# A change to a kernel

A Trainium2 kernel in Tile for eight cores. Each change is traced through the code before it is run; then its result is given, and at the end why.

## The inputs

From the reference program:

~~~python
kernel_name = 'mk_seq_postln_d1_jaxref_r8_0b10b1'
~~~

The reference program's inputs, by name, type and shape, before any split over the cores:

~~~text
L0_attn_x: bfloat16 [4, 1024, 128]
L0_attn_W_qkv: bfloat16 [128, 3072]
L0_attn_W_f: bfloat16 [64, 64]
L0_attn_b_f: bfloat16 [64]
L0_attn_W_out: bfloat16 [1024, 128]
L0_attn_b_out: bfloat16 [128]
L0_ffn_W_exp: bfloat16 [128, 512]
L0_ffn_b_exp: bfloat16 [512]
L0_ffn_up_weights: bfloat16 [9, 256, 2, 2]
L0_ffn_up_bias: bfloat16 [512]
L0_ffn_down_weights: bfloat16 [9, 256, 2, 2]
L0_ffn_W_con: bfloat16 [512, 128]
L0_ffn_b_con: bfloat16 [128]
L0_ffn_down_bias: bfloat16 [128]
~~~

## The kernel

This version passes the check below. Lines that stand in the diff are not repeated here, as marked.

~~~python
# ... lines 1 to 3 stand in the diff
from concourse.kernels.custom_comms.operand import DstId, remote_transfer
BF = mybir.dt.bfloat16
F32 = mybir.dt.float32
ACT = mybir.ActivationFunctionType
OP = mybir.AluOpType
GROUP = [list(range(8))]
K_ON_ACT = (1, 4, 7)
def input_shard_spec():
    return {
        "L0_attn_x": (("core_a", "core_b"), None, None),
        "L0_attn_W_out": ("hbm", None),
    }
def _phys(arm, rank):
    lg = arm.logical - arm.logical % 8 + rank
    return logical_to_physical_core_id(lg, arm.node_id_4 & 1, trn_type="TRN2")
def _send(cc, arm, rank, sem, src, dst):
    ph = _phys(arm, rank)
    pa = PhysicalAddress.from_phys(ph)
    mask = get_dma_mask_from_physical(arm.pa.phys, ph)
    cc.remote_dma_fused([remote_transfer(dst_ids=[DstId(rid=pa.rid, pnc=pa.pnc)], dma_engine_mask=mask,
                                         remote_sem=sem.sem, src=src, dst=dst)])
def _incs(arm, src_ranks):
    return sum(bin(get_dma_mask_from_physical(_phys(arm, s), arm.pa.phys)).count("1") for s in src_ranks)
def bc(ap, axis, n):
    ap = ap.unsqueeze(axis)
# ... lines 29 to 248 stand in the diff
            with nc.allow_low_precision(reason="elementwise reciprocal feeding a bf16 matmul"):
                nc.vector.reciprocal(out=rc[:], in_=bc(ne[:], 1, 4))
            rp = mm_bank(BF)
# ... lines 252 to 307 stand in the diff
                nc.gpsimd.tensor_tensor(out=t7[i][:], in0=bc(pv[:, :, i, :], 2, 2), in1=w7v[:, :, :, i, :], op=OP.mult)
            nc.gpsimd.tensor_tensor(out=t7[0][:], in0=t7[0][:], in1=t7[1][:], op=OP.add)
# ... lines 310 to 315 stand in the diff
        vb = T([128, 64], BF, "vb")
        for i in range(4):
            nc.gpsimd.tensor_scalar(out=vj[i][:], in0=wc[:, i, :], scalar1=cI[:, i % 2, i // 2:i // 2 + 1], scalar2=None, op0=OP.mult)
# ... lines 319 to 391 stand in the diff
~~~

## The check

Each version is built for the chip and then run in the instruction-level simulator with its race detector on. The run must end, and the outputs must be finite and agree with the reference within bounds. A version can fail by a data race, a semaphore race, a deadlock, NaN or inf, wrong values, a read of memory that it has not written, or a refusal by the build. The simulator fills memory that was never written with NaN and refuses most reads of bytes that still belong to an earlier tile. Tile gives a tile its slot at its first write; tiles of one tag take their slots in the order in which the code first writes them, while other ready work may be reordered; a deadlock over slots is found when the kernel is built.

## Change 1, to the kernel above

~~~diff
--- before.py
+++ after.py
@@ -1,3 +1,4 @@
+import ml_dtypes
 import numpy as np
 from concourse import bass, mybir
 from concourse.libnrt import PhysicalAddress, get_dma_mask_from_physical, logical_to_physical_core_id
@@ -29,220 +30,241 @@
     shape = list(ap.shape)
     shape[axis] = n
     return ap.broadcast_to(shape)
-def butterfly_stage(eng, new, cur, tmp, w, s, transposed):
-    cv = cur.rearrange("p (n b s) -> p n b s", b=2, s=s)
-    wv = w.rearrange("p (n s r c) -> p n s r c", s=s, r=2, c=2)
-    sel = [wv[:, :, :, 0, :], wv[:, :, :, 1, :]] if transposed else [wv[:, :, :, :, 0], wv[:, :, :, :, 1]]
-    nv = new.rearrange("p (n b s) -> p n b s", b=2, s=s)
-    tv = tmp.rearrange("p (n b s) -> p n b s", b=2, s=s)
-    for dst, half in ((nv, 0), (tv, 1)):
-        eng.tensor_tensor(out=dst, in0=bc(cv[:, :, half, :], 2, 2), in1=sel[half].rearrange("p n s o -> p n o s"), op=OP.mult)
-    eng.tensor_tensor(out=new, in0=new, in1=tmp, op=OP.add)
 def kernel(tc, ins, outs):
     nc = tc.nc
+    with tc.sbuf_pool(name="sb", bufs=1) as pool, tc.sbuf_pool(name="wk", bufs=2) as wk, \
+            tc.psum_pool(name="ps", bufs=1) as ps, tc.manual_schedule():
+        _body(tc, nc, ins, outs, pool, wk, ps)
+def _body(tc, nc, ins, outs, pool, wk, ps):
     x, out = ins["L0_attn_x"], outs[0]
     wqkv = ins["L0_attn_W_qkv"]
     up, dn = ins["L0_ffn_up_weights"], ins["L0_ffn_down_weights"]
-    with tc.sbuf_pool(name="sb", bufs=1) as pool, tc.sbuf_pool(name="wk", bufs=2) as wk, \
-            tc.psum_pool(name="ps", bufs=1) as ps:
-        def T(shape, dt, name):
-            return pool.tile(shape, dt, name=name)
-        def mm_bank(dt=F32):
-            return ps.tile([128, 512] if dt == F32 else [128, 1024], dt, name="mm", tag="mm", bufs=5)
-        idf = T([128, 128], F32, "idf")
-        ident = T([128, 128], BF, "ident")
-        ones = T([128, 128], BF, "ones")
-        warm = T([128, 512], BF, "warm")
-        bdf = T([128, 128], BF, "bdf")
-        kvbd = T([128, 4, 128], BF, "kvbd")
-        nc.vector.memset(warm[:], 0.5)
-        nc.vector.memset(ones[:], 1.0)
-        nc.vector.memset(bdf[:], 0.0)
-        nc.vector.memset(kvbd[:], 0.0)
-        nc.gpsimd.memset(idf[:], 1.0)
-        nc.gpsimd.affine_select(out=idf[:], in_=idf[:], compare_op=OP.is_equal, fill=0.0, base=0,
-                                pattern=[[-1, 128]], channel_multiplier=1)
-        nc.vector.tensor_copy(ident[:], idf[:])
-        pid = nc.sync.partition_id()
-        hb = pid % 2
-        J = pid // 2
-        xs = T([128, 2, 4, 128], BF, "xs")
-        xv = x[0].rearrange("(h p j) c -> h p j c", h=2, p=128)
-        wq = T([128, 3, 512], BF, "wq")
-        wv_ = wqkv[:, :].rearrange("c (t f) -> c t f", t=3)
-        nc.scalar.dma_start(out=bdf[0:64, 0:64], in_=ins["L0_attn_W_f"][:, :])
-        nc.scalar.dma_start(out=bdf[64:128, 64:128], in_=ins["L0_attn_W_f"][:, :])
-        nc.sync.dma_start(out=wq[:, 1], in_=wv_[:, 1, bass.ds(hb * 512, 512)])
-        nc.sync.dma_start(out=xs[:, 0], in_=xv[bass.ds(hb, 1)])
-        nc.sync.dma_start(out=xs[:, 1], in_=xv[bass.ds(1 - hb, 1)])
-        nc.sync.dma_start(out=wq[:, 0], in_=wv_[:, 0, bass.ds(hb * 512, 512)])
-        nc.sync.dma_start(out=wq[:, 2], in_=wv_[:, 2, bass.ds(hb * 512, 512)])
-        bfb = T([128, 64], BF, "bfb")
-        nc.scalar.dma_start(out=bfb[:], in_=ins["L0_attn_b_f"][:].partition_broadcast(128))
-        bqc = T([128, 1], BF, "bqc")
-        nc.scalar.dma_start(out=bqc[0:64], in_=ins["L0_attn_b_f"][:].unsqueeze(1), allow_slow_non_contiguous=True)
-        nc.scalar.dma_start(out=bqc[64:128], in_=ins["L0_attn_b_f"][:].unsqueeze(1), allow_slow_non_contiguous=True)
-        wo = T([128, 4, 128], BF, "wo")
-        nc.sync.dma_start(out=wo[:], in_=ins["L0_attn_W_out"][:, :].rearrange("(a p) c -> p a c", p=128))
-        wu = T([64, 7, 256], BF, "wu")
-        upv = up[:, :, :, :].rearrange("k (j p) r c -> j k (p r c)", j=4)
+    def T(shape, dt, name):
+        return pool.tile(shape, dt, name=name)
+    def mm_bank(dt=F32):
+        return ps.tile([128, 512] if dt == F32 else [128, 1024], dt, name="mm", tag="mm", bufs=5)
+    def const(arr, name):
+        return nc.inline_tensor(np.ascontiguousarray(arr.astype(ml_dtypes.bfloat16)), name=name)
+    xs = T([128, 2, 4, 128], BF, "xs")
+    xv = x[0].rearrange("(h p j) c -> h p j c", h=2, p=128)
+    bfv = ins["L0_attn_b_f"]
+    wfl = T([128, 64], BF, "wfl")
+    bfb = T([128, 64], BF, "bfb")
+    bqc = T([128, 1], BF, "bqc")
+    for h in range(2):
+        nc.scalar.dma_start(out=xs[:, h], in_=xv[h])
+    nc.scalar.dma_start(out=wfl[:], in_=bc(ins["L0_attn_W_f"][:, :], 0, 2))
+    nc.scalar.dma_start(out=bfb[:], in_=bfv[:].partition_broadcast(128))
+    nc.scalar.dma_start(out=bqc[:], in_=bc(bfv[:].unsqueeze(1), 0, 2), allow_slow_non_contiguous=True)
+    pid = nc.sync.partition_id()
+    hb = pid % 2
+    J = pid // 2
+    wq = T([128, 3, 512], BF, "wq")
+    wv_ = wqkv[:, :].rearrange("c (t f) -> c t f", t=3)
+    nc.sync.dma_start(out=wq[:, 1], in_=wv_[:, 1, bass.ds(hb * 512, 512)])
+    nc.sync.dma_start(out=wq[:, 0], in_=wv_[:, 0, bass.ds(hb * 512, 512)])
+    ident = T([128, 128], BF, "ident")
+    nc.gpsimd.memset(ident[:], 1.0)
+    nc.gpsimd.affine_select(out=ident[:], in_=ident[:], compare_op=OP.is_equal, fill=0.0, base=0,
+                            pattern=[[-1, 128]], channel_multiplier=1)
+    mhalf = T([128, 1], F32, "mhalf")
+    nc.gpsimd.memset(mhalf[:], -0.5)
+    hm = T([128, 2], F32, "hm")
+    nc.gpsimd.memset(hm[:], 0.0)
+    nc.gpsimd.memset(hm[0:64, 0:1], 1.0)
+    nc.gpsimd.memset(hm[64:128, 1:2], 1.0)
+    warm = T([128, 512], BF, "warm")
+    ones = T([128, 128], BF, "ones")
+    bdf = T([128, 128], BF, "bdf")
+    kvbd = T([128, 4, 128], BF, "kvbd")
+    wu = T([128, 1008], BF, "wu")
+    wd = T([128, 508], BF, "wd")
+    nc.vector.memset(warm[:], 0.0)
+    nc.vector.memset(ones[:], 1.0)
+    nc.vector.memset(wu[:], 0.0)
+    nc.vector.memset(bdf[:], 0.0)
+    nc.vector.memset(wd[:], 0.0)
+    nc.vector.memset(kvbd[:], 0.0)
+    dummy = T([128, 1], F32, "dummy")
+    nc.scalar.activation(out=dummy[:], in_=ones[:, 0:1], func=ACT.Gelu)
+    def rows(k):
+        return 128 - (128 >> k), 64 >> k
+    gpid = nc.gpsimd.partition_id()
+    p0 = {4: 0, 5: (gpid % 2) * 16, 6: (gpid % 4) * 16}
+    ucol = {}
+    col = 0
+    for k in range(7):
+        s = 1 << k
+        r0, nr = rows(k)
+        w = min(s, 16) * 4
+        src = up[k].rearrange("(j n p) r c -> n j p (r c)", j=4, n=nr)
+        if k > 4:
+            src = src[:, :, bass.ds(p0[k], 16), :]
+        nc.gpsimd.dma_start(out=wu[r0:r0 + nr, col:col + 4 * w].rearrange("n (j f) -> n j f", j=4),
+                            in_=src.rearrange("n j p f -> n j (p f)"))
+        ucol[k] = col
+        col += 4 * w
+    w78u = T([128, 4, 16, 4], BF, "w78u")
+    nc.gpsimd.dma_start(out=w78u[:].rearrange("p n q f -> p n (q f)"),
+                        in_=up[7:9].rearrange("k (n p) r c -> (k n) p (r c)", n=2)[:, bass.ds(16 * gpid, 16)]
+                        .rearrange("n q f -> n (q f)").partition_broadcast(128))
+    ehc = np.zeros((128, 2, 128), np.float32)
+    for k in range(7):
+        for j in range(128):
+            ehc[rows(k)[0] + (j >> (k + 1)), (j >> k) & 1, j] = 1.0
+    eh = T([128, 2, 128], BF, "eh")
+    nc.sync.dma_start(out=eh[:], in_=const(ehc, "ehc")[:, :, :])
+    nc.sync.dma_start(out=wq[:, 2], in_=wv_[:, 2, bass.ds(hb * 512, 512)])
+    we = T([128, 512], BF, "we")
+    nc.sync.dma_start(out=we[:], in_=ins["L0_ffn_W_exp"][:, :])
+    selc = np.zeros((128, 4, 128), np.float32)
+    for a in range(4):
         for j in range(4):
-            nc.sync.dma_start(out=wu[16 * j:16 * j + 16], in_=upv[j, 0:7].partition_broadcast(16))
-        wd = T([128, 7, 256], BF, "wd")
-        dnv = dn[:, :, :, :].rearrange("k (j p) r c -> j k (p r c)", j=4)
-        nc.sync.dma_start(out=wd[:], in_=dnv[bass.ds(J, 1), 0:7].squeeze(0).partition_broadcast(128))
-        u0c = np.zeros((64, 240), np.float32)
-        for p in range(64):
-            u0c[p, 112 + p % 16] = 1.0
-        u0d = nc.inline_tensor(u0c, name="u0c")
-        u = [T([64, 128], F32, "u0"), T([64, 128], F32, "u1")]
-        nc.sync.dma_start(out=u[0][:], in_=u0d[:, bass.ds(112 - 16 * pid, 128)])
-        w7u = T([128, 2, 16, 4], BF, "w7u")
-        w8u = T([128, 2, 16, 4], BF, "w8u")
-        for dst, k in ((w7u, 7), (w8u, 8)):
-            src = up[k].rearrange("(n p) r c -> n p (r c)", n=2)[:, bass.ds(16 * pid, 16)]
-            nc.sync.dma_start(out=dst[:], in_=src.partition_broadcast(128))
-        w7d = T([128, 2], BF, "w7d")
-        w8d = T([128, 2, 2], BF, "w8d")
-        nc.sync.dma_start(out=w7d[:], in_=dn[7].rearrange("(n p) r c -> n c p r", n=2)[bass.ds(J // 2, 1), bass.ds(J % 2, 1)].squeeze(0).squeeze(0),
+            for b in range(2):
+                selc[32 * a + 8 * j + 2 * a + b, j, 64 * b:64 * b + 64] = 1.0
+    sel = T([128, 4, 128], BF, "sel")
+    nc.sync.dma_start(out=sel[:], in_=const(selc, "selc")[:, :, :])
+    wo = T([128, 4, 128], BF, "wo")
+    nc.sync.dma_start(out=wo[:], in_=ins["L0_attn_W_out"][:, :].rearrange("(a p) c -> p a c", p=128))
+    bex = T([128, 4], BF, "bex")
+    nc.sync.dma_start(out=bex[:], in_=ins["L0_ffn_b_exp"][:].rearrange("(j p) -> p j", p=128), allow_slow_non_contiguous=True)
+    for k in range(7):
+        r0, nr = rows(k)
+        c0 = 4 * ((1 << k) - 1)
+        nc.sync.dma_start(out=wd[r0:r0 + nr, c0:c0 + (4 << k)],
+                          in_=dn[k].rearrange("(j n p) r c -> j n (p r c)", j=4, n=nr)[bass.ds(J, 1)].squeeze(0))
+    w7d = T([128, 2], BF, "w7d")
+    w8d = T([128, 2, 2], BF, "w8d")
+    nc.sync.dma_start(out=w7d[:], in_=dn[7].rearrange("(n p) r c -> n c p r", n=2)[bass.ds(J // 2, 1), bass.ds(J % 2, 1)].squeeze(0).squeeze(0),
+                      allow_slow_non_contiguous=True)
+    for i in range(2):
+        nc.sync.dma_start(out=w8d[:, i], in_=dn[8].rearrange("(n p) r c -> c n p r", n=2)[bass.ds(J // 2, 1), i].squeeze(0),
                           allow_slow_non_contiguous=True)
-        for i in range(2):
-            nc.sync.dma_start(out=w8d[:, i], in_=dn[8].rearrange("(n p) r c -> c n p r", n=2)[bass.ds(J // 2, 1), i].squeeze(0),
-                              allow_slow_non_contiguous=True)
-        wc = T([128, 4, 64], BF, "wc")
-        nc.sync.dma_start(out=wc[:], in_=ins["L0_ffn_W_con"][:, :].rearrange("(i p) c -> p i c", p=128)[:, :, bass.ds(hb * 64, 64)])
-        we = T([128, 512], BF, "we")
-        nc.sync.dma_start(out=we[:], in_=ins["L0_ffn_W_exp"][:, :])
-        bex = T([128, 4], BF, "bex")
-        ubc = T([128, 4], BF, "ubc")
-        nc.sync.dma_start(out=bex[:], in_=ins["L0_ffn_b_exp"][:].rearrange("(j p) -> p j", p=128), allow_slow_non_contiguous=True)
-        nc.sync.dma_start(out=ubc[:], in_=ins["L0_ffn_up_bias"][:].rearrange("(j p) -> p j", p=128), allow_slow_non_contiguous=True)
-        brow = T([2, 128], BF, "brow")
-        bout = T([1, 128], BF, "bout")
-        nc.sync.dma_start(out=brow[0:1], in_=ins["L0_ffn_b_con"][:].unsqueeze(0))
-        nc.sync.dma_start(out=brow[1:2], in_=ins["L0_ffn_down_bias"][:].unsqueeze(0))
-        nc.sync.dma_start(out=bout[:], in_=ins["L0_attn_b_out"][:].unsqueeze(0))
-        selc = np.zeros((128, 4, 128), np.float32)
-        for a in range(4):
-            for j in range(4):
-                for b in range(2):
-                    selc[32 * a + 8 * j + 2 * a + b, j, 64 * b:64 * b + 64] = 1.0
-        cst = T([128, 4, 128], F32, "cst")
-        cstd = nc.inline_tensor(selc, name="selc")
-        nc.scalar.dma_start(out=cst[:], in_=cstd[:, :, :])
-        sel = T([128, 4, 128], BF, "sel")
-        nc.gpsimd.tensor_copy(sel[:], cst[:])
-        mhalf = T([128, 1], F32, "mhalf")
-        nc.gpsimd.memset(mhalf[:], -0.5)
-        hm = T([128, 2], F32, "hm")
-        nc.gpsimd.memset(hm[:], 0.0)
-        nc.gpsimd.memset(hm[0:64, 0:1], 1.0)
-        nc.gpsimd.memset(hm[64:128, 1:2], 1.0)
-        w1r = T([128, 8, 128], BF, "w1r")
-        w2r = T([128, 8, 64], BF, "w2r")
-        peer = T([128, 512], BF, "peer")
-        every = T([128, 8, 512], BF, "every")
-        nc.gpsimd.memset(every[:], 0.0)
-        wps = mm_bank()
-        for _ in range(6):
-            nc.tensor.matmul(wps[:], lhsT=ones[:], rhs=warm[:], start=True, stop=True)
-        negb = T([128, 64], BF, "negb")
-        nc.vector.tensor_scalar(out=negb[:], in0=bfb[:], scalar1=-1.0, scalar2=None, op0=OP.mult)
-        bb = T([128, 8, 64], BF, "bb")
-        nc.gpsimd.tensor_copy(bb[:], bc(bfb[:], 1, 8))
-        bq = T([128, 1], F32, "bq")
-        nc.vector.tensor_copy(bq[:], bqc[:])
+    wc = T([128, 4, 64], BF, "wc")
+    nc.sync.dma_start(out=wc[:], in_=ins["L0_ffn_W_con"][:, :].rearrange("(i p) c -> p i c", p=128)[:, :, bass.ds(hb * 64, 64)])
+    bout = T([1, 128], BF, "bout")
+    nc.sync.dma_start(out=bout[:], in_=ins["L0_attn_b_out"][:].unsqueeze(0))
+    ubc = T([128, 4], BF, "ubc")
+    nc.sync.dma_start(out=ubc[:], in_=ins["L0_ffn_up_bias"][:].rearrange("(j p) -> p j", p=128), allow_slow_non_contiguous=True)
+    brow = T([2, 128], BF, "brow")
+    nc.sync.dma_start(out=brow[0:1], in_=ins["L0_ffn_b_con"][:].unsqueeze(0))
+    nc.sync.dma_start(out=brow[1:2], in_=ins["L0_ffn_down_bias"][:].unsqueeze(0))
+    ppid = nc.tensor.partition_id()
+    hbp = ppid % 2
+    wps = mm_bank()
+    for _ in range(5):
+        nc.tensor.matmul(wps[:], lhsT=warm[:, 0:128], rhs=warm[:], start=True, stop=True)
+    nc.vector.tensor_copy(bdf[0:64, 0:64], wfl[0:64])
+    nc.vector.tensor_copy(bdf[64:128, 64:128], wfl[64:128])
+    negb = T([128, 64], BF, "negb")
+    nc.vector.tensor_scalar(out=negb[:], in0=bfb[:], scalar1=-1.0, scalar2=None, op0=OP.mult)
+    bb = T([128, 8, 64], BF, "bb")
+    nc.gpsimd.tensor_copy(bb[:], bc(bfb[:], 1, 8))
+    w1r = T([128, 8, 128], BF, "w1r")
+    w2r = T([128, 8, 64], BF, "w2r")
+    peer = T([128, 512], BF, "peer")
+    every = T([128, 8, 512], BF, "every")
+    with tc.collective(replica_groups=GROUP, shared_outs=[w1r[:], w2r[:], peer[:], every[:]], sems=5) as cc:
         xT = T([128, 8, 128], BF, "xT")
-        wf = [None, None]
-        def fold(t):
-            pt = mm_bank(BF)
-            for a in range(4):
-                nc.tensor.transpose(pt[:, a * 128:(a + 1) * 128], wq[:, t, a * 128:(a + 1) * 128], ident[:])
-            wt = T([128, 4, 128], BF, f"wt{t}")
-            nc.vector.tensor_copy(wt[:].rearrange("p a b -> p (a b)"), pt[:, 0:512])
-            pf = mm_bank()
-            for a in range(4):
-                nc.tensor.matmul(pf[:, a * 128:(a + 1) * 128], lhsT=wt[:, a, :], rhs=bdf[:], start=True, stop=True)
-            wf[t] = T([128, 512], BF, f"wf{t}")
-            nc.scalar.copy(wf[t][:], pf[:])
+        wf = [T([128, 512], BF, "wf0"), T([128, 512], BF, "wf1")]
         def xtrans(h):
             pt = mm_bank(BF)
             for j in range(4):
                 nc.tensor.transpose(pt[:, j * 128:(j + 1) * 128], xs[:, h, j, :], ident[:])
-            nc.scalar.copy(xT[:, 4 * h:4 * h + 4, :].rearrange("p a b -> p (a b)"), pt[:, 0:512])
+            nc.vector.tensor_copy(xT[:, 4 * h:4 * h + 4, :].rearrange("p a b -> p (a b)"), pt[:, 0:512])
+        wts = {}
+        def fold_a(t):
+            pt = mm_bank(BF)
+            for a in range(4):
+                nc.tensor.transpose(pt[:, a * 128:(a + 1) * 128], wq[:, t, a * 128:(a + 1) * 128], ident[:])
+            wts[t] = T([128, 4, 128], BF, f"wt{t}")
+            nc.vector.tensor_copy(wts[t][:].rearrange("p a b -> p (a b)"), pt[:, 0:512])
+        def fold_b(t):
+            pf = mm_bank()
+            for a in range(4):
+                nc.tensor.matmul(pf[:, a * 128:(a + 1) * 128], lhsT=wts[t][:, a, :], rhs=bdf[:], start=True, stop=True)
+            nc.scalar.copy(wf[t][:], pf[:])
         xtrans(0)
-        fold(1)
         xtrans(1)
+        fold_a(1)
+        bq = T([128, 1], F32, "bq")
+        nc.vector.tensor_copy(bq[:], bqc[:])
+        kb = T([128, 1], F32, "kb")
+        dve_tiles = [t for t in range(8) if t not in K_ON_ACT]
+        nc.vector.tensor_scalar(out=kb[:], in0=bq[:], scalar1=128.0 * len(dve_tiles), scalar2=None, op0=OP.mult)
+        fold_b(1)
         gT = ps.tile([128, 512], F32, name="gT", tag="acc", bufs=2)
         sm = ps.tile([128, 64], F32, name="sm", tag="sm", bufs=1)
         xflat = xs[:].rearrange("p h j c -> p (h j) c")
-        dve_tiles = [t for t in range(8) if t not in K_ON_ACT]
-        kts = []
-        first_small = True
-        for t in range(8):
+        kts = {}
+        def k_feat(t):
             pk = mm_bank()
             nc.tensor.matmul(pk[:], lhsT=xT[:, t, :], rhs=wf[1][:], start=True, stop=t not in K_ON_ACT)
-            kt = wk.tile([128, 512], BF, name="kt", tag="kt", bufs=3)
+            kt = wk.tile([128, 512], BF, name="kt", tag="kt", bufs=4)
             if t in K_ON_ACT:
                 nc.tensor.matmul(pk[:], lhsT=ones[0:1, :], rhs=bb[0:1].rearrange("p h d -> p (h d)"), start=False, stop=True)
                 nc.scalar.activation(out=kt[:], in_=pk[:], func=ACT.Relu)
             else:
                 nc.vector.tensor_tensor(out=kt[:].rearrange("p (h d) -> p h d", d=64), in0=pk[:].rearrange("p (h d) -> p h d", d=64),
                                         in1=bc(negb[:], 1, 8), op=OP.max)
+            kts[t] = kt
+        def k_acc(t):
+            kt = kts[t]
             nc.tensor.matmul(gT[:], lhsT=xflat[:, t, :], rhs=kt[:], start=t == 0, stop=t == 7)
             for a in range(4):
-                nc.tensor.matmul(sm[:, a:a + 1], lhsT=kt[:, a * 128:(a + 1) * 128], rhs=ones[:, 0:1], start=first_small,
+                nc.tensor.matmul(sm[:, a:a + 1], lhsT=kt[:, a * 128:(a + 1) * 128], rhs=ones[:, 0:1], start=t == 0 and a == 0,
                                  stop=t == 7, skip_group_check=True)
-                first_small = False
             if t in dve_tiles:
                 nc.tensor.matmul(sm[:, 4:5], lhsT=xflat[:, t, :], rhs=ones[:, 0:1], start=False, stop=t == dve_tiles[-1],
                                  skip_group_check=True)
-        fold(0)
+        qts = {}
+        def q_feat(h, a):
+            off = hbp * 4 if h == 0 else 4 - hbp * 4
+            pq = mm_bank()
+            nc.tensor.matmul(pq[:], lhsT=wf[0][:, a * 128:(a + 1) * 128],
+                             rhs=xT[:, bass.ds(off, 4), :].rearrange("p a b -> p (a b)"), start=True, stop=True)
+            qt = wk.tile([128, 512], BF, name="qt", tag="qt", bufs=8)
+            nc.scalar.activation(out=qt[:], in_=pq[:], func=ACT.Relu, bias=bq[:])
+            qts[h, a] = qt
+        k_feat(0)
+        k_feat(1)
+        fold_a(0)
+        k_feat(2)
+        k_acc(0)
+        k_acc(1)
+        fold_b(0)
+        k_feat(3)
+        k_acc(2)
+        k_feat(4)
+        k_acc(3)
+        k_feat(5)
+        k_acc(4)
+        k_feat(6)
+        k_acc(5)
+        k_feat(7)
+        k_acc(6)
+        q_feat(1, 0)
+        k_acc(7)
         sms = T([128, 5], F32, "sms")
         nc.vector.tensor_copy(sms[:], sm[:, 0:5])
         ks = T([128, 4], F32, "ks")
-        kb = T([128, 1], F32, "kb")
-        nc.vector.tensor_scalar(out=kb[:], in0=bq[:], scalar1=128.0 * len(dve_tiles), scalar2=None, op0=OP.mult)
         nc.vector.tensor_scalar(out=ks[:], in0=sms[:, 0:4], scalar1=kb[:], scalar2=None, op0=OP.add)
+        ks2 = T([128, 4, 2], BF, "ks2")
+        nc.vector.tensor_tensor(out=ks2[:], in0=bc(ks[:], 2, 2), in1=bc(hm[:], 1, 4), op=OP.mult)
         gts = T([128, 512], BF, "gts")
         nc.vector.scalar_tensor_tensor(out=gts[:], in0=bb[:].rearrange("p h d -> p (h d)"), scalar=sms[:, 4:5], in1=gT[:],
                                        op0=OP.mult, op1=OP.add)
-        ks2 = T([128, 4, 2], BF, "ks2")
-        nc.vector.tensor_tensor(out=ks2[:], in0=bc(ks[:], 2, 2), in1=bc(hm[:], 1, 4), op=OP.mult)
+        q_feat(1, 1)
+        q_feat(1, 2)
+        q_feat(1, 3)
         nrm = ps.tile([128, 2, 4, 8], F32, name="nrm", tag="sm", bufs=1)
-        pkv = mm_bank()
-        for a in range(4):
-            nc.tensor.matmul(pkv[:, a * 128:(a + 1) * 128], lhsT=wq[:, 2, a * 128:(a + 1) * 128], rhs=gts[:, a * 128:(a + 1) * 128],
-                             start=True, stop=True)
-        pkv4 = pkv[:].rearrange("p (a d) -> p a d", a=4)
-        nc.scalar.copy(kvbd[0:64, :, 0:64], pkv4[0:64, :, 0:64])
-        nc.vector.tensor_copy(kvbd[64:128, :, 64:128], pkv4[64:128, :, 64:128])
-        pm = mm_bank()
-        for a in range(4):
-            nc.tensor.matmul(pm[:, a * 128:(a + 1) * 128], lhsT=kvbd[:, a, :], rhs=wo[:, a, :], start=True, stop=True)
-        mh = T([128, 4, 128], BF, "mh")
-        nc.scalar.copy(mh[:].rearrange("p a c -> p (a c)"), pm[:])
-        attp = {}
-        for h in (1, 0):
-            att = ps.tile([128, 512], F32, name=f"att{h}", tag="acc", bufs=2)
-            attp[h] = att
-            if h == 0:
-                nc.tensor.matmul(att[:], lhsT=ident[:], rhs=xs[:, 0].rearrange("p j c -> p (j c)"), start=True, stop=False,
-                                 skip_group_check=True)
-                nc.tensor.matmul(att[:].rearrange("p (j c) -> p j c", j=4), lhsT=ones[0:1, :], rhs=bc(bout[:], 1, 4),
-                                 start=False, stop=False, skip_group_check=True)
-            qts = []
-            for a in range(4):
-                pq = mm_bank()
-                nc.tensor.matmul(pq[:], lhsT=wf[0][:, a * 128:(a + 1) * 128],
-                                 rhs=xT[:, 4 * h:4 * h + 4, :].rearrange("p a b -> p (a b)"), start=True, stop=True)
-                qt = wk.tile([128, 512], BF, name="qt", tag="qt", bufs=8)
-                nc.scalar.activation(out=qt[:], in_=pq[:], func=ACT.Relu, bias=bq[:])
-                qts.append(qt)
+        rts = {}
+        def norm_sums(h):
             for a in range(4):
                 for j in range(4):
-                    nc.tensor.matmul(nrm[:, h, j, 2 * a:2 * a + 2], lhsT=qts[a][:, j * 128:(j + 1) * 128], rhs=ks2[:, a, :],
+                    nc.tensor.matmul(nrm[:, h, j, 2 * a:2 * a + 2], lhsT=qts[h, a][:, j * 128:(j + 1) * 128], rhs=ks2[:, a, :],
                                      start=True, stop=True, skip_group_check=True)
+        def norm_inv(h):
             ne = wk.tile([128, 32], F32, name="ne", tag="ne")
             nc.vector.tensor_scalar(out=ne[:], in0=nrm[:, h].rearrange("p j e -> p (j e)"), scalar1=1e-6, scalar2=None, op0=OP.add)
             rc = wk.tile([128, 4, 32], BF, name="rc", tag="rc")
@@ -252,56 +274,103 @@
             nc.tensor.transpose(rp[:, 0:128], rc[:].rearrange("p g e -> p (g e)"), ident[:])
             rt = wk.tile([128, 128], BF, name="rt", tag="rt")
             nc.vector.tensor_copy(rt[:], rp[:, 0:128])
-            pns = [mm_bank() for a in range(4)]
+            rts[h] = rt
+        attp = {}
+        def spread(h, a):
+            pn = mm_bank()
             for j in range(4):
-                for a in range(4):
-                    nc.tensor.matmul(pns[a][:, j * 128:(j + 1) * 128], lhsT=sel[32 * a:32 * a + 32, j, :], rhs=rt[32 * a:32 * a + 32, :],
-                                     start=True, stop=True)
-            for a in range(4):
-                qn = wk.tile([128, 512], BF, name="qn", tag="qn", bufs=3)
-                nc.vector.tensor_tensor(out=qn[:], in0=qts[a][:], in1=pns[a][:], op=OP.mult)
-                for j in range(4):
-                    nc.tensor.matmul(att[:, j * 128:(j + 1) * 128], lhsT=qn[:, j * 128:(j + 1) * 128], rhs=mh[:, a, :],
-                                     start=(h == 1 and a == 0 and j == 0), stop=(h == 1 and a == 3), skip_group_check=True)
+                nc.tensor.matmul(pn[:, j * 128:(j + 1) * 128], lhsT=sel[32 * a:32 * a + 32, j, :], rhs=rts[h][32 * a:32 * a + 32, :],
+                                 start=True, stop=True)
+            qn = wk.tile([128, 512], BF, name="qn", tag="qn", bufs=3)
+            nc.vector.tensor_tensor(out=qn[:], in0=qts[h, a][:], in1=pn[:], op=OP.mult)
+            qts[h, a] = qn
+        def attend(h, a):
+            for j in range(4):
+                nc.tensor.matmul(attp[h][:, j * 128:(j + 1) * 128], lhsT=qts[h, a][:, j * 128:(j + 1) * 128], rhs=mh[:, a, :],
+                                 start=(h == 1 and a == 0 and j == 0), stop=(h == 1 and a == 3), skip_group_check=True)
+        norm_sums(1)
+        pkv = mm_bank()
+        for a in range(4):
+            nc.tensor.matmul(pkv[:, a * 128:(a + 1) * 128], lhsT=wq[:, 2, a * 128:(a + 1) * 128], rhs=gts[:, a * 128:(a + 1) * 128],
+                             start=True, stop=True)
+        pkv4 = pkv[:].rearrange("p (a d) -> p a d", a=4)
+        norm_inv(1)
+        nc.scalar.copy(kvbd[0:64, :, 0:64], pkv4[0:64, :, 0:64])
+        nc.scalar.copy(kvbd[64:128, :, 64:128], pkv4[64:128, :, 64:128])
+        spread(1, 0)
+        pm = mm_bank()
+        for a in range(4):
+            nc.tensor.matmul(pm[:, a * 128:(a + 1) * 128], lhsT=kvbd[:, a, :], rhs=wo[:, a, :], start=True, stop=True)
+        mh = T([128, 4, 128], BF, "mh")
+        nc.scalar.copy(mh[:].rearrange("p a c -> p (a c)"), pm[:])
+        spread(1, 1)
+        q_feat(0, 0)
+        spread(1, 2)
+        q_feat(0, 1)
+        attp[1] = ps.tile([128, 512], F32, name="att1", tag="acc", bufs=2)
+        attend(1, 0)
+        spread(1, 3)
+        q_feat(0, 2)
+        attend(1, 1)
+        q_feat(0, 3)
+        attend(1, 2)
+        norm_sums(0)
+        norm_inv(0)
+        attend(1, 3)
         half = T([128, 512], BF, "half")
         nc.scalar.copy(half[:], attp[1][:])
-        ut = T([64, 128], F32, "ut")
-        cur = 0
-        for k in range(6, -1, -1):
-            butterfly_stage(nc.vector, u[1 - cur][:], u[cur][:], ut[:], wu[:, k, :], 2 ** k, True)
-            cur = 1 - cur
-        ub = T([64, 128], BF, "ub")
-        nc.vector.tensor_copy(ub[:], u[cur][:])
-        d = [T([128, 128], F32, "d0"), T([128, 128], F32, "d1")]
-        dt_ = T([128, 128], F32, "dt")
-        src = idf
-        for k in range(7):
-            dst = d[k % 2]
-            butterfly_stage(nc.gpsimd, dst[:], src[:], dt_[:], wd[:, k, :], 2 ** k, False)
-            src = dst
-        db = T([128, 128], BF, "db")
-        nc.gpsimd.tensor_copy(db[:], src[:])
+        spread(0, 0)
+        pu = mm_bank()
+        wuv = wu[:].rearrange("p (f c) -> p f c", c=2)
+        for c in range(2):
+            nc.tensor.matmul(pu[:, 0:120], lhsT=eh[:, c, :], rhs=wuv[:, 0:120, c], start=c == 0, stop=c == 1, skip_group_check=True)
+        for k in range(4, 7):
+            rbit = (ppid // (1 << (k - 4))) % 2
+            wk_ = wu[:, ucol[k]:ucol[k] + 256].rearrange("p (f r c) -> p f r c", r=2, c=2)
+            for c in range(2):
+                nc.tensor.matmul(pu[:, 120 + 64 * (k - 4):184 + 64 * (k - 4)], lhsT=eh[:, c, :],
+                                 rhs=wk_[:, :, bass.ds(rbit, 1), c], start=False, stop=c == 1, skip_group_check=True)
+        us = T([128, 312], F32, "us")
+        nc.scalar.copy(us[:], pu[:, 0:312])
+        pd = mm_bank()
+        wdv = wd[:].rearrange("p (f c) -> p f c", c=2)
+        for c in range(2):
+            nc.tensor.matmul(pd[:, 0:254], lhsT=eh[:, c, :], rhs=wdv[:, :, c], start=c == 0, stop=c == 1)
+        ds_ = T([128, 254], F32, "ds")
+        nc.scalar.copy(ds_[:], pd[:, 0:254])
         pt = mm_bank(BF)
-        nc.tensor.transpose(pt[:, 0:64], ub[:], ident[0:64, 0:64])
         for j in range(4):
-            nc.tensor.transpose(pt[:, 128 + j * 128:256 + j * 128], we[:, j * 128:(j + 1) * 128], ident[:])
-        bt = T([128, 4, 16], BF, "bt")
-        nc.scalar.copy(bt[:].rearrange("p j q -> p (j q)"), pt[:, 0:64])
+            nc.tensor.transpose(pt[:, j * 128:(j + 1) * 128], we[:, j * 128:(j + 1) * 128], ident[:])
         weT = T([128, 4, 128], BF, "weT")
-        nc.scalar.copy(weT[:].rearrange("p j c -> p (j c)"), pt[:, 128:640])
+        nc.scalar.copy(weT[:].rearrange("p j c -> p (j c)"), pt[:, 0:512])
         bexb = T([128, 4, 128], BF, "bexb")
         nc.gpsimd.tensor_copy(bexb[:], bc(bex[:], 2, 128))
+        def grow(tab, off, k, n, cur, new):
+            s = 1 << k
+            nc.gpsimd.tensor_tensor(out=new[:, 0:n * 2 * s].rearrange("p (n r s) -> p n r s", n=n, r=2),
+                                    in0=tab[:, off:off + n * 2 * s].rearrange("p (n s r) -> p n r s", n=n, r=2),
+                                    in1=bc(cur.rearrange("p (n s) -> p n s", n=n), 2, 2), op=OP.mult)
+            return new[:, 0:n * 2 * s]
+        ua = [T([128, 64], F32, "ua0"), T([128, 64], F32, "ua1")]
+        ub = T([128, 4, 16], BF, "ub")
+        cur = us[:, 0:8]
+        for k in range(1, 4):
+            cur = grow(us, 4 * (2 * (1 << k) - 2), k, 4, cur, ua[k % 2])
+        for k in range(4, 7):
+            new = ub[:].rearrange("p j q -> p (j q)") if k == 6 else ua[k % 2][:]
+            nc.gpsimd.tensor_tensor(out=new, in0=cur, in1=us[:, 120 + 64 * (k - 4):184 + 64 * (k - 4)], op=OP.mult)
+            cur = new
         pp = mm_bank()
         for j in range(4):
-            nc.tensor.matmul(pp[:, j * 16:j * 16 + 16], lhsT=weT[:, j, :], rhs=bt[:, j, :], start=True, stop=True)
-            nc.tensor.matmul(pp[:, 64 + j * 16:80 + j * 16], lhsT=bexb[:, j, :], rhs=bt[:, j, :], start=True, stop=True)
+            nc.tensor.matmul(pp[:, j * 16:j * 16 + 16], lhsT=weT[:, j, :], rhs=ub[:, j, :], start=True, stop=True)
+            nc.tensor.matmul(pp[:, 64 + j * 16:80 + j * 16], lhsT=bexb[:, j, :], rhs=ub[:, j, :], start=True, stop=True)
         pre = T([128, 2, 4, 16], F32, "pre")
         nc.scalar.copy(pre[:].rearrange("p g j q -> p (g j q)"), pp[:, 0:128])
         w1p = T([128, 2, 4, 16], BF, "w1p")
         t7 = [T([128, 2, 2, 16], F32, f"t7{i}") for i in range(2)]
         t8 = [T([128, 2, 2, 16], F32, f"t8{i}") for i in range(2)]
-        w7v = w7u[:].rearrange("p n q (r c) -> p n r c q", r=2)
-        w8v = w8u[:].rearrange("p n q (r c) -> p n r c q", r=2)
+        w7v = w78u[:, 0:2].rearrange("p n q (r c) -> p n r c q", r=2)
+        w8v = w78u[:, 2:4].rearrange("p n q (r c) -> p n r c q", r=2)
         for g in range(2):
             pv = pre[:, g].rearrange("p (j1 j0) q -> p j1 j0 q", j1=2)
             for i in range(2):
@@ -310,6 +379,14 @@
             for i in range(2):
                 nc.gpsimd.tensor_tensor(out=t8[i][:], in0=bc(t7[0][:, i], 2, 2), in1=w8v[:, :, :, i, :], op=OP.mult)
             nc.gpsimd.tensor_tensor(out=w1p[:, g].rearrange("p (i1 i0) q -> p i0 i1 q", i1=2), in0=t8[0][:], in1=t8[1][:], op=OP.add)
+        i1 = cc.remote_dma_broadcast_einops(w1r[:], w1p[:].rearrange("p g j q -> p (g j q)"), remote_sem=cc.sems[0], repeat="R p f -> S p R f")
+        for arm in tc.SwitchCoreId([mybir.EngineType.Pool], n=128):
+            _send(cc, arm, (arm.logical % 8) ^ 1, cc.sems[2], half[:], peer[:])
+        da = [T([128, 128], F32, "da0"), T([128, 128], F32, "da1")]
+        db = T([128, 128], BF, "db")
+        cur = ds_[:, 0:2]
+        for k in range(1, 7):
+            cur = grow(ds_, 2 * ((1 << k) - 1), k, 1, cur, db if k == 6 else da[k % 2])
         cI = T([128, 2, 2], F32, "cI")
         nc.gpsimd.tensor_tensor(out=cI[:], in0=w8d[:], in1=bc(w7d[:], 2, 2), op=OP.mult)
         vj = [T([128, 64], F32, f"vj{i}") for i in range(4)]
@@ -319,73 +396,112 @@
         nc.gpsimd.tensor_tensor(out=vj[0][:], in0=vj[0][:], in1=vj[1][:], op=OP.add)
         nc.gpsimd.tensor_tensor(out=vj[2][:], in0=vj[2][:], in1=vj[3][:], op=OP.add)
         nc.gpsimd.tensor_tensor(out=vb[:], in0=vj[0][:], in1=vj[2][:], op=OP.add)
+        att0 = ps.tile([128, 512], F32, name="att0", tag="acc", bufs=2)
+        attp[0] = att0
+        nc.tensor.matmul(att0[:].rearrange("p (j c) -> p j c", j=4), lhsT=ones[0:1, :], rhs=bc(bout[:], 1, 4),
+                         start=True, stop=False, skip_group_check=True)
+        nc.tensor.matmul(att0[:], lhsT=ident[:], rhs=xs[:, bass.ds(hbp, 1)].rearrange("p h j c -> p (h j c)"), start=False, stop=False,
+                         skip_group_check=True)
+        spread(0, 1)
+        attend(0, 0)
+        spread(0, 2)
+        attend(0, 1)
+        spread(0, 3)
+        attend(0, 2)
         pt2 = mm_bank(BF)
         nc.tensor.transpose(pt2[:, 0:128], db[:], ident[:])
         dT = T([128, 128], BF, "dT")
         nc.scalar.copy(dT[:], pt2[:, 0:128])
+        attend(0, 3)
         pw2 = mm_bank()
         nc.tensor.matmul(pw2[:, 0:64], lhsT=dT[:], rhs=vb[:], start=True, stop=True)
         w2p = T([128, 64], BF, "w2p")
         nc.scalar.copy(w2p[:], pw2[:, 0:64])
-        with tc.collective(replica_groups=GROUP, shared_outs=[w1r[:], w2r[:], peer[:], every[:]], sems=4) as cc:
-            i1 = cc.remote_dma_broadcast_einops(w1r[:], w1p[:].rearrange("p g j q -> p (g j q)"), remote_sem=cc.sems[0], repeat="R p f -> S p R f")
-            i2 = cc.remote_dma_broadcast_einops(w2r[:], w2p[:], remote_sem=cc.sems[1], repeat="R p f -> S p R f")
-            for arm in tc.SwitchCoreId([mybir.EngineType.Pool], n=128):
-                _send(cc, arm, (arm.logical % 8) ^ 1, cc.sems[2], half[:], peer[:])
-            cc.wait_inc(cc.sems[0], i1, acquire=[w1r[:]])
-            cc.wait_inc(cc.sems[1], i2, acquire=[w2r[:]])
-            cc.wait_inc(cc.sems[2], 16, acquire=[peer[:]])
-            w1 = T([128, 2, 4, 128], BF, "w1")
-            for g in range(2):
-                nc.gpsimd.tensor_copy(w1[:, g].rearrange("p i (r q) -> p i r q", q=16),
-                                      w1r[:].rearrange("p r (g i q) -> p g i r q", g=2, i=4)[:, g])
-            sm2 = ps.tile([128, 64], F32, name="sm2", tag="sm", bufs=1)
-            for i in range(4):
-                nc.tensor.matmul(sm2[:, i:i + 1], lhsT=w1[0:1, 1, i, :], rhs=ones[0:1, 0:1], start=True, stop=True, skip_group_check=True)
-            b1 = T([128, 4], F32, "b1")
-            nc.vector.tensor_tensor(out=b1[:], in0=sm2[:, 0:4], in1=ubc[:], op=OP.add)
-            def layernorm(src, dst):
-                sv = src[:].rearrange("p (j c) -> p j c", j=4)
-                st = wk.tile([128, 4, 6], F32, name="st", tag="st")
-                mv = wk.tile([128, 4, 2], F32, name="mv", tag="mv")
-                for j in range(4):
-                    nc.vector.bn_stats(out=st[:, j, :], in_=sv[:, j, :])
-                    nc.vector.bn_aggr(out=mv[:, j, :], in_=st[:, j, :])
-                rs = wk.tile([128, 4], F32, name="rs", tag="rs")
-                for j in range(4):
-                    nc.vector.tensor_scalar(out=mv[:, j, 1:2], in0=mv[:, j, 1:2], scalar1=1e-5, scalar2=None, op0=OP.add)
-                    nc.gpsimd.tensor_tensor(out=rs[:, j:j + 1], in0=mv[:, j, 1:2], in1=mhalf[:], op=OP.pow)
-                for j in range(4):
-                    nc.vector.tensor_scalar(out=dst[:, j, :], in0=sv[:, j, :], scalar1=mv[:, j, 0:1], scalar2=rs[:, j:j + 1],
-                                            op0=OP.subtract, op1=OP.mult)
-            nc.tensor.matmul(attp[0][:], lhsT=ident[:], rhs=peer[:], start=False, stop=True, skip_group_check=True)
-            x1 = T([128, 4, 128], BF, "x1")
-            layernorm(attp[0], x1)
+        cc.wait_inc(cc.sems[2], 16, acquire=[peer[:]])
+        nc.tensor.matmul(att0[:], lhsT=ident[:], rhs=peer[:], start=False, stop=True, skip_group_check=True)
+        i2 = cc.remote_dma_broadcast_einops(w2r[:], w2p[:], remote_sem=cc.sems[1], repeat="R p f -> S p R f")
+        cc.wait_inc(cc.sems[0], i1, acquire=[w1r[:]])
+        w1 = T([128, 2, 4, 128], BF, "w1")
+        for g in range(2):
+            nc.gpsimd.tensor_copy(w1[:, g].rearrange("p i (r q) -> p i r q", q=16),
+                                  w1r[:].rearrange("p r (g i q) -> p g i r q", g=2, i=4)[:, g])
+        lns = {}
+        def ln_stats(src, g, key):
+            sv = src[:].rearrange("p (j c) -> p j c", j=4)
+            st = wk.tile([128, 2, 6], F32, name="st", tag="st", bufs=4)
+            mv = wk.tile([128, 2, 2], F32, name="mv", tag="mv", bufs=4)
+            for j in range(2):
+                nc.vector.bn_stats(out=st[:, j, :], in_=sv[:, 2 * g + j, :])
+                nc.vector.bn_aggr(out=mv[:, j, :], in_=st[:, j, :])
+            nc.vector.tensor_scalar(out=mv[:, :, 1:2], in0=mv[:, :, 1:2], scalar1=1e-5, scalar2=None, op0=OP.add)
+            rs = wk.tile([128, 2], F32, name="rs", tag="rs", bufs=4)
+            nc.gpsimd.tensor_tensor(out=rs[:].unsqueeze(2), in0=mv[:, :, 1:2], in1=bc(mhalf[:], 1, 2), op=OP.pow)
+            lns[key] = sv, mv, rs
+        def ln_apply(key, g, dst):
+            sv, mv, rs = lns[key]
+            for j in range(2):
+                nc.vector.tensor_scalar(out=dst[:, 2 * g + j, :], in0=sv[:, 2 * g + j, :], scalar1=mv[:, j, 0:1], scalar2=rs[:, j:j + 1],
+                                        op0=OP.subtract, op1=OP.mult)
+        x1 = T([128, 4, 128], BF, "x1")
+        x1T = T([128, 4, 128], BF, "x1T")
+        yo = T([128, 4, 128], BF, "yo")
+        ln_stats(att0, 0, "a0")
+        ln_stats(att0, 1, "a1")
+        ln_apply("a0", 0, x1)
+        ln_apply("a1", 1, x1)
+        sm2 = ps.tile([128, 64], F32, name="sm2", tag="sm", bufs=1)
+        for i in range(4):
+            nc.tensor.matmul(sm2[:, i:i + 1], lhsT=w1[0:1, 1, i, :], rhs=ones[0:1, 0:1], start=True, stop=True, skip_group_check=True)
+        b1 = T([128, 4], F32, "b1")
+        nc.vector.tensor_tensor(out=b1[:], in0=sm2[:, 0:4], in1=ubc[:], op=OP.add)
+        y = ps.tile([128, 512], F32, name="y", tag="acc", bufs=2)
+        nc.tensor.matmul(y[:].rearrange("p (j c) -> p j c", j=4), lhsT=ones[0:2, :], rhs=bc(brow[:], 1, 4),
+                         start=True, stop=False, skip_group_check=True)
+        for g in range(2):
             pt3 = mm_bank(BF)
-            for j in range(4):
-                nc.tensor.transpose(pt3[:, j * 128:(j + 1) * 128], x1[:, j, :], ident[:])
-            x1T = T([128, 512], BF, "x1T")
-            nc.scalar.copy(x1T[:], pt3[:, 0:512])
-            y = ps.tile([128, 512], F32, name="y", tag="acc", bufs=2)
-            nc.tensor.matmul(y[:], lhsT=ident[:], rhs=x1[:].rearrange("p j c -> p (j c)"), start=True, stop=False, skip_group_check=True)
-            nc.tensor.matmul(y[:].rearrange("p (j c) -> p j c", j=4), lhsT=ones[0:2, :], rhs=bc(brow[:], 1, 4),
-                             start=False, stop=False, skip_group_check=True)
-            for i in range(4):
-                ph = mm_bank()
-                nc.tensor.matmul(ph[:], lhsT=w1[:, 0, i, :], rhs=x1T[:], start=True, stop=True)
-                hg = wk.tile([128, 512], BF, name="hg", tag="hg", bufs=2)
-                nc.scalar.activation(out=hg[:], in_=ph[:], func=ACT.Gelu, bias=b1[:, i:i + 1])
-                for j in range(4):
-                    nc.tensor.matmul(y[:, j * 128:(j + 1) * 128], lhsT=hg[:, j * 128:(j + 1) * 128],
-                                     rhs=w2r[:, 2 * i:2 * i + 2, :].rearrange("p a c -> p (a c)"), start=False, stop=i == 3, skip_group_check=True)
-            yo = T([128, 4, 128], BF, "yo")
-            layernorm(y, yo)
+            for j in range(2):
+                nc.tensor.transpose(pt3[:, j * 128:(j + 1) * 128], x1[:, 2 * g + j, :], ident[:])
+            nc.scalar.copy(x1T[:, 2 * g:2 * g + 2].rearrange("p j c -> p (j c)"), pt3[:, 0:256])
+        cc.wait_inc(cc.sems[1], i2, acquire=[w2r[:]])
+        hgs = {}
+        def ffn_up(g, i):
+            ph = mm_bank()
+            nc.tensor.matmul(ph[:, 0:256], lhsT=w1[:, 0, i, :], rhs=x1T[:, 2 * g:2 * g + 2].rearrange("p j c -> p (j c)"), start=True, stop=True)
+            hg = wk.tile([128, 256], BF, name="hg", tag="hg", bufs=4)
+            nc.scalar.activation(out=hg[:], in_=ph[:, 0:256], func=ACT.Gelu, bias=b1[:, i:i + 1])
+            hgs[g, i] = hg
+        def ffn_down(g, i):
+            for j in range(2):
+                nc.tensor.matmul(y[:, (2 * g + j) * 128:(2 * g + j + 1) * 128], lhsT=hgs[g, i][:, j * 128:(j + 1) * 128],
+                                 rhs=w2r[:, 2 * i:2 * i + 2, :].rearrange("p a c -> p (a c)"), start=False, stop=i == 3, skip_group_check=True)
+        seq = [(g, i) for g in range(2) for i in range(4)]
+        for n, (g, i) in enumerate(seq):
+            if i == 0:
+                nc.tensor.matmul(y[:, g * 256:(g + 1) * 256], lhsT=ident[:], rhs=x1[:, 2 * g:2 * g + 2].rearrange("p j c -> p (j c)"),
+                                 start=False, stop=False, skip_group_check=True)
+            ffn_up(g, i)
+            if n >= 2:
+                ffn_down(*seq[n - 2])
+            if n == 5:
+                ln_stats(y, 0, "y0")
+                ln_apply("y0", 0, yo)
+        ffn_down(*seq[6])
+        ffn_down(*seq[7])
+        ov = out[:, :, :].rearrange("b (h p j) c -> p (b h) j c", h=2, p=128)
+        def gather(g):
+            sem = cc.sems[3 + g]
             for arm in tc.SwitchCoreId([mybir.EngineType.Pool], n=128):
                 r = arm.logical % 8
                 if r == 0:
-                    cc.wait_inc(cc.sems[3], _incs(arm, range(1, 8)), acquire=[every[:]])
+                    cc.wait_inc(sem, _incs(arm, range(1, 8)), acquire=[every[:, :, g * 256:(g + 1) * 256]])
                 else:
-                    _send(cc, arm, 0, cc.sems[3], yo[:].rearrange("p j c -> p (j c)"), every[:, r])
-        ov = out[:, :, :].rearrange("b (h p j) c -> p (b h) (j c)", h=2, p=128)
-        nc.scalar.dma_start(out=ov[:, 0], in_=yo[:].rearrange("p j c -> p (j c)"))
-        nc.sync.dma_start(out=ov[:, 1:8], in_=every[:, 1:8])
+                    _send(cc, arm, 0, sem, yo[:, 2 * g:2 * g + 2].rearrange("p j c -> p (j c)"), every[:, r, g * 256:(g + 1) * 256])
+        gather(0)
+        ln_stats(y, 1, "y1")
+        ln_apply("y1", 1, yo)
+        gather(1)
+    nc.scalar.dma_start(out=ov[:, 0].rearrange("p j c -> p (j c)"), in_=yo[:].rearrange("p j c -> p (j c)"))
+    ev = every[:].rearrange("p r (j c) -> p r j c", c=128)
+    for g in range(2):
+        nc.sync.dma_start(out=ov[:, 1:8, 2 * g:2 * g + 2].rearrange("p r j c -> p r (j c)"),
+                          in_=every[:, 1:8, g * 256:(g + 1) * 256])
~~~

### Trace

1. The diff, in order:
- `ml_dtypes` is imported. `butterfly_stage` goes. `_body` runs under `tc.manual_schedule()`.
- Loads: `xs` holds absolute halves. `wfl`, `bqc`, `ident` and the memsets are new or moved. `every` loses its `memset`.
- `wu` [128,1008], `wd` [128,508], `w78u` and `eh` replace the replicated tables.
- The collective opens early with `sems=5`. K, Q, norm and spread become functions (tags mm 5, acc 2, sm 1, kt 4, qt 8, qn 3).
- `pu`, `pd` and `grow` compute the butterflies.
- The peer send moves ahead, `i2` follows the peer wait, the layernorm splits in two, and the gather splits over `sems[3]` and `sems[4]`.

2. Row packing. `rows(k)` gives (0,64), (64,32), (96,16), (112,8), (120,4), (124,2), (126,1). Row 127 stays zero from `nc.vector.memset(wu[:], 0.0)` and the `wd` memset. The `wu` columns are 16+32+64+128 = 240, then three blocks of 256, together 1008. The `wd` columns are 4*127 = 508. Both match their tiles.

3. Does `eh` pick the right weights? `ehc[rows(k)[0] + (j >> (k + 1)), (j >> k) & 1, j]` gives output partition j the row n = j>>(k+1) and c = bit k of j. The removed transposed stage, run from k=6 down, takes w_k[x>>(k+1), q mod 2^k, r=q bit, c=x bit]. These agree. The other rows of those columns are zero.

4. Column offsets in `pu`. The first pair writes 0:120, then 120:184, 184:248 and 248:312, inside 512 fp32. Only the very first matmul has start true. On the Trainium skill's PSUM page it clears the bits of the whole bank, so a later block's c=0 overwrites and its c=1 adds. That is the wanted sum.

5. `grow` for u: offsets 8, 24, 56 with widths 16, 32, 64 end at 120. The buffers go `us[:,0:8]` -> ua1 -> ua0 -> ua1, then ua0, ua1, `ub`. For k=5 and k=6, `p0` is (pid%2)*16 and (pid%4)*16, which is q mod 2^k for q = 16*pid+p. `rbit` is the matching bit of pid. For d: offsets 2, 6, ..., 126 with widths 4, ..., 128 end at 254, and k=6 lands in `db`. Removed and new factors agree. All `grow` operands are in SBUF, so Pool may take them.

6. `w78u`: `up[7:9]` gives (k n) = 4 groups and 16 pairs. `w78u[:, 0:2]` is level 7 and `2:4` level 8, the old contents of `w7u` and `w8u`.

7. Absolute halves. `q_feat(0, a)` uses `off = hbp * 4`, the core's own half, and h=1 uses `4 - hbp * 4`. `att0` adds `xs[:, bass.ds(hbp, 1)]`. The K sums run over all eight tiles in either order. `half` is the partner's half and goes to logical^1. Nothing is swapped.

8. PSUM slots: mm 5 + acc 2 + sm 1 = 8 banks. acc: gT slot 0, att1 slot 1, att0 slot 0 after the `gts` read, y slot 1 after the `half` copy. sm: `sm` is read by `sms` before `norm_sums(1)`, and `nrm` is read twice before `sm2`. Each mm tile is evacuated by ACT or DVE within a few instructions. No tile needs a slot whose release is written after it.

9. qn with three slots: `spread(1,0..2)` fill them, and `attend(1, 0)` is written before `spread(1, 3)`. `spread(0, 0)` needs (1,1), which `attend(1, 1)` frees earlier. qt has eight tiles in eight slots. kt has four slots and at most three live tiles. No cycle.

10. Cross-core waits. Each core issues i1 and the peer send before `cc.wait_inc(cc.sems[2], 16...)`, then `i2`, and only afterwards waits on sems[0] and sems[1]. `vb` and `db` come before the first wait, so `w2p` can finish. In `gather(0)` rank 0 waits for seven senders, none of which waits on rank 0 after that point. Semaphores 3 and 4 are separate, so the second half cannot fill the first wait.

11. Reading y early. At n=5 `ffn_down(*seq[3])` has closed columns 0:256, and `ln_stats(y, 0, "y0")` reads them while later matmuls write 256:512 of the same bank. Both accesses go through one tile, so the dependency tracking serializes them by bank. `yo[:, 0:2]` is sent while `yo[:, 2:4]` is written; the bytes are disjoint.

12. Small operands: `bc(mhalf[:], 1, 2)` is [128,2,1], matching `rs[:].unsqueeze(2)` and `mv[:, :, 1:2]`. `x1T[:, 2 * g:2 * g + 2]` is 256 columns against `ph[:, 0:256]`. The constants are already bf16, so the HWDGE loads of `eh` and `sel` do not cast.

13. The removed `nc.gpsimd.memset(every[:], 0.0)`: who writes `every` now? The printed lines have one writer, `_send(cc, arm, 0, sem, ..., every[:, r, ...])`, whose destination is always rank 0. For r = 1..7 it fills rank 0's `every[:, 1:8]` in both halves, 7*512 elements per partition. Rank 0's wait acquires them.

14. On rank 3, say, the arm only sends. No core writes rank 3's `every`. Yet the closing loop stands outside the switch: `nc.sync.dma_start(out=ov[:, 1:8, 2 * g:2 * g + 2]..., in_=every[:, 1:8, g * 256:(g + 1) * 256])`. Every rank runs it. Earlier the read returned the zeros of the memset. Now ranks 1 to 7 read bytes that nothing wrote, which the simulator holds as NaN, and copy them into their `out`. `shared_outs` declares the tile and puts no data in it.

15. Could that be harmless? The former ranks 1 to 7 delivered zeros for the other shards, so their values were evidently not compared with the whole reference. That leaves room for a check that looks only at rank 0. The stated check, however, names a read of memory the version has not written, and finite outputs. `peer`, `w1r` and `w2r` have no such gap: on every rank a remote write and a wait precede the read.

16. Weighing. The rewritten arithmetic, slots and semaphores close. The one fault, met on every schedule, is the read of unwritten `every` on ranks 1 to 7 at the final DMA, with NaN in their outputs as its consequence. The forecast is a read of never-written memory; the doubt is whether those ranks are examined.

Verdict before the run: it reads memory that it has not written, or goes out of bounds (chance of passing: 42 in 100).

### Result

The version read memory that it had not written, or went out of bounds.

~~~text
concourse.bass_interp.WorkerFailure: Worker process crashed during simulation: 2 (exit code 1), 3 (exit code 1), 4 (exit code 1), 5 (exit code 1), 6 (exit code 1), 7 (exit code 1), 8 (exit code 1)
Worker 2 raised RuntimeError: Attempt to read data for sbuf tensor every_202 (id: 38) accessed memory that's uninitialized
(The other workers' errors are in this exception's `raised`, and on stderr.)
~~~

## Trying a fix

Step 14 found this fault: `every_202` in worker 2's message is the `every` tile, and workers 2 to 8 fit ranks 1 to 7, with rank 0 absent. The zero fill must return, before the collective shares the tile, so that no remote write precedes it.

~~~diff
--- before.py
+++ after.py
@@ -165,4 +165,5 @@
     peer = T([128, 512], BF, "peer")
     every = T([128, 8, 512], BF, "every")
+    nc.gpsimd.memset(every[:], 0.0)
     with tc.collective(replica_groups=GROUP, shared_outs=[w1r[:], w2r[:], peer[:], every[:]], sems=5) as cc:
         xT = T([128, 8, 128], BF, "xT")
~~~

The memset writes all 4096 elements per partition of `every` on each rank, so the closing loads read zeros or gathered data. It adds no tile. The new risk is an order between this local write and the earlier-opened collective's remote writes; standing before `tc.collective` should cover it. A race or wrong value that the stopped workers hid is the larger doubt. Chance of passing: 82 in 100.

The patched version passed the check.

The run confirms the cure: on ranks 1 to 7 the closing DMAs again copy defined zeros, and no race with the remote writes was reported. It was not run on a chip. The patch gives up one part of the change, the dropped fill, and also fills rank 0's rows that peers overwrite. Keeping ranks 1 to 7 from the closing read would be another place; it would leave rows of their `out` unwritten. The forecast's "closing loads" are stores from `every` to `out`.

## Why change 1 failed

The deciding rule comes from the check: a version fails by a read of memory that it has not written. Before the change, `nc.gpsimd.memset(every[:], 0.0)` protected the closing read, which every rank ran then too.

On a chip (not run) ranks 1 to 7 of the failing version would copy leftover SBUF bytes into their own `out`. Rank 0's result would be unaffected. Whether the other ranks' `out` is ever used is not printed.

The trace in hindsight. Steps 13 and 14 decided it, and they hold.

Step 10 is false in "before the first wait, so `w2p` can finish": by default `cc.wait_inc` executes nothing and holds no engine; this core's later accesses to the acquired buffers wait for the count. That `w2p` can finish holds without that argument.

Step 8 is false in "Each mm tile is evacuated by ACT or DVE": `wps` takes the warm-up matmuls and is never read. Its slot waits only for those matmuls, so the count of slots stands.

Step 15's "evidently not compared" is a sound inference: the first version left zeros on ranks 1 to 7 and passed, and the patched version does so again. It could not save change 1, because the read is refused on those ranks before any comparison. The NaN in `out` of steps 14 and 16 was not reached.

The recounted numbers hold: 240 + 3*256 = 1008, 4*127 = 508, 7*512 elements. The crash alone does not settle the arithmetic of the other closed steps; the patched version keeps those lines and passed.

To carry over. When a change removes the initial fill of a buffer that peers write remotely, list for each rank who writes it and who reads it, especially reads placed after a per-core switch that every rank executes.
